# A change to a kernel

A Trainium2 kernel in raw Bass. Each change is traced through the code before it is run; then its result is given, and at the end why.

## The inputs

From the reference program:

~~~python
kernel_name = 'mk_seq_preln_d1_jaxref_r8_515cb0'
~~~

The reference program's inputs, by name, type and shape:

~~~text
L0_attn_x: float32 [8, 512, 256]
L0_attn_Wq: float32 [256, 256]
L0_attn_bq: float32 [256]
L0_attn_Wk: float32 [64, 256]
L0_attn_bk: float32 [64]
L0_attn_Wv: float32 [64, 256]
L0_attn_bv: float32 [64]
L0_attn_Wo: float32 [256, 256]
L0_attn_bo: float32 [256]
L0_ffn_gate_w: float32 [64, 256]
L0_ffn_gu_w: float32 [64, 128, 256]
L0_ffn_dp_w: float32 [64, 256, 64]
L0_ffn_sh_gate_w: float32 [64, 256]
L0_ffn_sh_up_w: float32 [64, 256]
L0_ffn_sh_down_w: float32 [256, 64]
L0_ffn_sh_gate1_w: float32 [1, 256]
~~~

## The kernel

This version passes the check below. Parts that the changes do not touch are left out, as marked.

~~~python
from contextlib import ExitStack
import numpy as np
import concourse.bass as bass
from concourse import mybir
F32 = mybir.dt.float32
F32R = mybir.dt.float32r
BF16 = mybir.dt.bfloat16
I32 = mybir.dt.int32
U32 = mybir.dt.uint32
ALU = mybir.AluOpType
ACT = mybir.ActivationFunctionType
AX = mybir.AxisListType
P = 128
BATCH, SEQ, D = 8, 512, 256
HEADS, KV_HEADS, HEAD_D = 16, 4, 16
KV_D = KV_HEADS * HEAD_D
QK_D = D + KV_D
QKV_D = D + 2 * KV_D
PAIRS_OF_HEADS = HEADS // 2
TILES = SEQ // P
TOKENS = BATCH * SEQ
ALL_TILES = TOKENS // P
KC = D // P
EXPERTS, INNER, TOP = 64, 64, 8
GU = 2 * INNER
# ... lines 26 to 33 stand in the diff
C_IDENT, C_MASK1, C_MASK2, C_TRI, C_PIDX = 0, P, 2 * P, 3 * P, 4 * P
C_COS = 5 * P
C_SIN = C_COS + TILES * 8
C_NSIN = C_SIN + TILES * 8
C_BQKV = C_NSIN + TILES * 8
C_BO = C_BQKV + QKV_D
C_BLK = C_BO + D
C_DSTC = C_BLK + BLOCKS
C_DIGIT = C_DSTC + ALL_TILES * TOP
C_END = C_DIGIT + 4
def held(value):
    return max(value, 0) if isinstance(value, int) else value
def build(nc, x, const, wqkv, wo, wroute, wgu, wdp, wshd, out):
    rows_d = nc.dram_tensor("rows_d", (BLOCKS * P, ROW), F32, kind="Internal").ap()
    res_d = nc.dram_tensor("res_d", (ROUTED, D), F32, kind="Internal").ap()
    x2_d = nc.dram_tensor("x2_d", (TOKENS, D + SHARED), F32, kind="Internal").ap()
    x_v = x.rearrange("b (t p) h -> (b t) p h", p=P)
    x2_v = x2_d.rearrange("(t p) h -> t p h", p=P)
    with ExitStack() as top:
        sem = lambda n: top.enter_context(nc.semaphore(n))
        ksb = lambda n, s, d: top.enter_context(nc.sbuf_tensor(n, s, d))
# ... lines 55 to 60 stand in the diff
        waits_met = sem("waits_met")
        with ExitStack() as ctx:
            sb = lambda n, s, d: ctx.enter_context(nc.sbuf_tensor(n, s, d))
            ps = lambda n, s: ctx.enter_context(nc.psum_tensor(n, s, F32))
            two = lambda n, s, d: [sb(f"{n}{k}", s, d) for k in range(2)]
            taken_up = [0]
            def room(*shape):
                at = taken_up[0]
                taken_up[0] += int(np.prod(shape))
# ... lines 70 to 85 left out
            ks = sb("ks", [P, KV_HEADS, 2, 4, 32], F32R)
# ... lines 87 to 96 left out
            blank = sb("blank", [P, ROW], F32)
# ... lines 98 to 112 left out
            pay = two("pay", [P, TILES, ROW], F32)
# ... lines 114 to 117 left out
            etop = sb("etop", [P, TILES, TOP], F32)
# ... lines 119 to 154 left out
            def blanks_for(b):
                blocks = (b + 1) * SEQ * TOP // P + EXPERTS - 1
                return min(BLANKS, -(-blocks // PIECE))
            UNIT = 5
            SLOTS = PAIRS_OF_HEADS * UNIT
# ... lines 160 to 163 left out
            def banks(h, par, t):
                first = isinstance(h, int) and h * 2 + par == 0
# ... lines 166 to 205 left out
            block = ctx.enter_context(nc.Block())
            @block.sync
            def _(sp):
                for t in range(TILES):
                    sp.dma_start(xin[:, t, :], x_v[t]).then_inc(s_x[t], 16)
                sp.dma_start(cst[:], const).then_inc(s_const, 16)
                sp.dma_start(wqkv_s[:], wqkv).then_inc(s_const, 16)
                sp.dma_start(wo_s[:], wo).then_inc(s_late, 16)
                sp.dma_start(wroute_s[:], wroute).then_inc(s_late, 16)
                sp.dma_start(shd_w[0:INNER, :], wshd).then_inc(s_late, 16)
                def pre(h, par, t, k):
                    tile = (h * 2 + par) * TILES + t
                    if k == -PRE_AT and not (isinstance(h, int) and h * 2 + par == 0):
                        sp.wait_ge(s_xn, held(tile - TILES + 1))
                        sp.dma_start(xin[:, t, :], x_v[bass.ds(tile, 1)].rearrange("a p h -> p (a h)")
                                     ).then_inc(s_x[t], 16)
                def post(h, par, t, k):
                    tile = (h * 2 + par) * TILES + t
                    if k == 0:
                        sp.wait_ge(s_xb, held(tile - 1))
                        sp.dma_start(xr[t % 2][:], x_v[bass.ds(tile, 1)].rearrange("a p h -> p (a h)")
                                     ).then_inc(s_xr[t % 2], 16)
                    if k == 7:
                        sp.wait_ge(s_x2, tile + 1)
                        sp.wait_ge(s_pre, tile + 1)
                        sp.dma_start(x2_v[bass.ds(tile, 1)].rearrange("a p h -> p (a h)"), x2[t % 2][:]
                                     ).then_inc(s_x2out[t % 2], 16)
                program(sp, {"pre": pre, "post": post})
                sp.wait_ge(s_x2out[0], 16 * ALL_TILES // 2)
                sp.wait_ge(s_x2out[1], 16 * ALL_TILES // 2)
# ... lines 236 to 243 stand in the diff
                pool.memset(taken[:], 0.0)
                pool.memset(ks[:].bitcast(F32), 0.0)
                for k in range(2):
                    pool.memset(v1[k][:], 0.0)
                    pool.memset(qs[k][:].bitcast(F32), 0.0)
# ... lines 249 to 253 left out
                for ab in range(2):
                    pool.memset(ks[:, :, ab, 3, ab:ab + 1].bitcast(F32), 1.0)
                    last = pool.memset(ks[:, :, ab, 3, ab + 2:ab + 3].bitcast(F32), 1.0)
                last.then_inc(s_memset, 1)
                pool.wait_ge(s_const, 32)
                def pre(h, par, t, k):
                    tile, u = (h * 2 + par) * TILES + t, t % 2
                    if k == 0:
                        pool.wait_ge(s_ln1, tile + 1)
                        pool.sem_inc(waits_met)
                        pool.tensor_scalar(rstd[u][:], mv[u][:, 1:2], EPS, None, ALU.add).then_inc(s_var1, 1)
# ... lines 265 to 274 left out
                def post(h, par, t, k):
# ... lines 276 to 280 left out
                    if k == 2:
                        pool.wait_ge(s_ln2, tile + 1)
                        pool.sem_inc(waits_met)
                        pool.tensor_scalar(rstd2[u][:], mv2[u][:, 1:2], EPS, None, ALU.add).then_inc(s_var2, 1)
                        pool.wait_ge(s_var2, tile + 1)
                        pool.tensor_tensor(rstd2[u][:], rstd2[u][:], minus_half[:], ALU.pow).then_inc(s_rstd2, 1)
                def route(h, par, k):
                    b = h * 2 + par
                    c = lambda k, n=1: col[:, k:k + n]
                    def chained(ins, step):
                        ins.then_inc(s_pool, 1)
                        pool.wait_ge(s_pool, b * STEPS + step)
                        pool.sem_inc(waits_met)
                    STEPS = 12
                    if k == 0:
# ... lines 296 to 299 left out
                        pool.tensor_copy(pay[par][:, :, C_DST:C_DST + TOP],
                                         cst[:, bass.ds(C_DSTC + b * (TILES * TOP), TILES * TOP)]
                                         .rearrange("p (t k) -> p t k", k=TOP))
                    if k == 2:
                        pool.wait_ge(s_cnt, b + 1)
                        pool.sem_inc(waits_met)
                        chained(pool.tensor_scalar(c(5), c(4), P / 2 - 0.5, 1.0 / P, ALU.add, ALU.mult), 1)
                        chained(pool.tensor_scalar(c(5), c(5), 2.0 ** 23, None, ALU.add), 2)
                        chained(pool.tensor_scalar(c(6), c(5), -(2.0 ** 23), float(P), ALU.add, ALU.mult), 3)
                        pool.tensor_tensor(c(7), c(6), c(1), ALU.subtract).then_inc(s_new, 1)
                        chained(pool.tensor_scalar(c(12), c(0), c(2), 1.0, ALU.add, ALU.add), 4)
# ... lines 311 to 317 stand in the diff
                        chained(pool.tensor_tensor(c(10), c(8), c(1), ALU.subtract), 6)
                        chained(pool.tensor_tensor(c(14), c(10), c(2), ALU.subtract), 7)
                        pool.tensor_tensor(diag[:], cst[0:EXPERTS, C_IDENT:C_IDENT + EXPERTS].unsqueeze(1)
                                           .to_broadcast([EXPERTS, 3, EXPERTS]),
                                           c(12, 3).unsqueeze(2).to_broadcast([EXPERTS, 3, EXPERTS]),
                                           ALU.mult).then_inc(s_diag, 1)
                        chained(pool.tensor_tensor(c(9), c(8), c(7), ALU.add), 8)
                        chained(pool.tensor_scalar(c(11), c(7), 0.0, c(14), ALU.is_gt, ALU.mult), 9)
                        chained(pool.tensor_tensor(c(2), c(2), c(11), ALU.add), 10)
                        chained(pool.tensor_copy(c(0), c(4)), 11)
                        chained(pool.tensor_copy(c(1), c(6)), 12)
                    if k == 11:
                        pool.wait_ge(s_slot, b + 1)
                        pool.sem_inc(waits_met)
                        pool.tensor_scalar(slot_i[par][:], slot_f[:], -1.0, None, ALU.add).then_inc(s_sloti, 1)
                def scatter(h, par, n):
                    b = h * 2 + par
                    if n == 0:
                        pool.wait_ge(s_sloti, b + 1)
                        pool.wait_ge(s_rw, b + 1)
                        pool.sem_inc(waits_met)
                        for piece in range(blanks_for(b) if isinstance(b, int) else BLANKS):
                            pool.wait_ge(s_blank[piece], 16)
                    t, k = divmod(n, TOP)
                    pool.indirect_dma_start(
                        rows_d, bass.IndirectOffsetOnAxis(ap=slot_i[par][:, t, k:k + 1], axis=0),
                        pay[par][:, t, :], None).then_inc(s_scat[par], 16)
# ... lines 345 to 348 left out
            def _(pe):
# ... lines 350 to 352 left out
                def pre(h, par, t, k):
                    tile, u = (h * 2 + par) * TILES + t, t % 2
                    psp, ago = banks(h, par, t)
                    if k == 2:
                        pe.wait_ge(s_xn, tile + 1)
                        pe.wait_ge(s_split, held(4 * (tile - ago + 1) - 1))
                        for c in range(KC):
                            last = pe.transpose(psp[:, 0, c * P:(c + 1) * P], xn[u][:, c * P:(c + 1) * P], ident)
                        last.then_inc(s_xnT_ps, 1)
                    if k == 3:
                        pe.wait_ge(s_xnT, tile + 1)
                        pe.wait_ge(s_split, held(4 * (tile - ago + 1)))
                        for c in range(KC):
                            last = pe.matmul(psp[:, 1, 0:QKV_D], xnT[u][:, c, :], wqkv_s[:, c, :],
                                             start=(c == 0), stop=(c == KC - 1))
                        last.then_inc(s_qkv_ps, 1)
                    if k in (9, 10):
# ... lines 370 to 374 left out
                        for half in range(2):
                            if k == 10:
                                pe.wait_ge(s_split, 4 * tile + half + 1)
                            for n in range(4):
                                last = pe.transpose(psp[:, half, n * P:(n + 1) * P].bitcast(F32R),
# ... lines 380 to 409 left out
                def max_up(h, par, p, beside):
# ... lines 411 to 414 left out
                    for i in range(TILES):
                        last = pe.transpose(ps1[:, 0, i * P:(i + 1) * P].bitcast(F32R), mt[p % 2][:, i, :], ident_r[:])
# ... lines 417 to 449 left out
                def pv(h, par, g, kt):
# ... lines 451 to 455 left out
                    for hh in range(4):
# ... lines 457 to 460 left out
                        last = pe.matmul(psv[32 * hh:32 * hh + 32, kt * P:SEQ], v1[par][:, kt, g, :], rhs,
# ... lines 462 to 464 left out
                def post(h, par, t, k):
                    b = h * 2 + par
                    tile, u = b * TILES + t, t % 2
                    if k == 0:
# ... lines 469 to 474 left out
                        for g in range(KV_HEADS):
                            last = pe.transpose(psq[:, g * P:(g + 1) * P], oT[par][:, g, t * P:(t + 1) * P], ident)
                        last.then_inc(s_o_ps, 1)
                    if k == 1:
                        pe.wait_ge(s_y, tile + 1)
                        for c in range(KC):
                            last = pe.transpose(psq[:, c * P:(c + 1) * P], yb[u][:, c * P:(c + 1) * P], ident)
                        last.then_inc(s_yT_ps, 1)
                    if k == 2:
                        pe.wait_ge(s_yT, tile + 1)
                        for c in range(KC):
                            last = pe.matmul(psq[:, 0:D], yT[u][:, c, :], wo_s[:, c, :],
                                             start=(c == 0), stop=(c == KC - 1))
                        last.then_inc(s_att_ps, 1)
                    if k == 5:
                        pe.wait_ge(s_x2n, tile + 1)
                        for c in range(KC):
                            last = pe.transpose(psq[:, c * P:(c + 1) * P], pay[par][:, t, c * P:(c + 1) * P], ident)
# ... lines 493 to 627 left out
            def _(dve):
# ... lines 629 to 636 left out
                def pre(h, par, t, k):
                    tile, u = (h * 2 + par) * TILES + t, t % 2
                    psp, _ = banks(h, par, t)
# ... lines 640 to 667 left out
                    if k == 8:
# ... lines 669 to 673 left out
                        for ab in range(2):
                            c = slice(16 * ab, 16 * ab + 16)
                            last = dve.tensor_tensor(ks[:, :, ab, 1, c], kf, ks[:, :, ab, 0, c], ALU.subtract)
# ... lines 677 to 743 left out
                def route(h, par, k):
# ... lines 745 to 754 left out
                    if k == 4:
# ... lines 756 to 758 left out
                        dve.tensor_tensor(col[:, 3:4], psq[0:EXPERTS, 1:2], col[:, 3:4], ALU.add).then_inc(s_base, 1)
# ... lines 760 to 767 left out
                    if k == 9:
# ... lines 769 to 773 left out
                        dve.tensor_tensor(place[:], place[:], wide(1), ALU.mult).then_inc(s_pl, 1)
                        dve.wait_ge(s_pl, 4 * b + 2)
                        dve.tensor_tensor(place[:], rank, place[:], ALU.add).then_inc(s_pl, 1)
                        dve.wait_ge(s_pl, 4 * b + 3)
                        dve.tensor_tensor(place[:], place[:], chosen[:], ALU.mult).then_inc(s_pl, 1)
                    if k == 10:
                        dve.wait_ge(s_pl, 4 * b + 4)
                        dve.sem_inc(waits_met)
                        for t in range(TILES):
                            last = dve.max(slot_f[:, t, :], place[:, t, :])
                        last.then_inc(s_slot, 1)
                program(dve, {"pre": pre, "main": main, "post": post, "route": route})
# ... lines 786 to 848 stand in the diff
                                  ALU.mult).then_inc(e_neg, 1)
                dve.wait_ge(e_own_ps, 1)
                dve.tensor_copy(owner[:], psA[:, 0, 0:BLOCKS]).then_inc(e_own, 1)
                dve.wait_ge(e_own, 1)
                dve.tensor_tensor(digits[:], owner[0:1, :].rearrange("o (w r) -> o w r", r=4),
                                  cst[0:1, C_DIGIT:C_END].unsqueeze(1).to_broadcast([1, BLOCKS // 4, 4]),
                                  ALU.mult).then_inc(e_words, 1)
                dve.wait_ge(e_words, 1)
# ... lines 857 to 920 stand in the diff
                pe.matmul(psA[:, 0, 0:BLOCKS], pidx_neg[:], taken[:], start=True, stop=True).then_inc(e_own_ps, 1)
# ... lines 922 to 1103 stand in the diff
    c[:, C_IDENT:C_IDENT + P] = np.eye(P)
    c[:, C_MASK1:C_MASK1 + P] = np.where(p[None, :] > p[:, None], MASKED, 0.0)
    c[:, C_MASK2:C_MASK2 + P] = np.where(p[:, None] > p[None, :], MASKED, 0.0)
    c[:, C_TRI:C_TRI + P] = p[:, None] < p[None, :]
    c[:, C_PIDX:C_PIDX + P] = p[:, None]
    i = np.arange(1, HEAD_D // 2 + 1, dtype=np.float32)
    thetas = np.float32(10000.0) ** (np.float32(-2.0) * (i - np.float32(1.0)) / np.float32(HEAD_D))
    ang = np.arange(1, SEQ + 1, dtype=np.float32)[:, None] * thetas.astype(np.float32)
    for at, table in ((C_COS, np.cos(ang)), (C_SIN, np.sin(ang)), (C_NSIN, -np.sin(ang))):
# ... lines 1113 to 1148 left out
~~~

## The check

Each version is built for the chip and then run in the instruction-level simulator with its race detector on. The run must end, and the outputs must be finite and agree with the reference within bounds. A version can fail by a data race, a semaphore race, a deadlock, NaN or inf, wrong values, a read of memory that it has not written, or a refusal by the build. The simulator fills memory that was never written with NaN and refuses most reads of bytes that still belong to an earlier tile.

## Change 1, to the kernel above

~~~diff
--- before.py
+++ after.py
@@ -26,8 +26,8 @@
 SHARED = 2 * INNER + 1
 ROUTED = TOKENS * TOP
 BLOCKS = ROUTED // P + EXPERTS
-ROW = D + 3 * TOP
-C_IDX, C_RW, C_DST = D, D + TOP, D + 2 * TOP
+ROW = D + 2 * TOP
+C_IDX, C_DST = D, D + TOP
 EPS = 1e-5
 MASKED = -1e30
 SKIP = 65536.0
@@ -55,6 +55,7 @@
         cst = ksb("cst", [P, C_END], F32)
         shd_w = ksb("shd_w", [P, D], F32)
         taken = ksb("taken", [EXPERTS, BLOCKS], F32)
+        rw_all = ksb("rw_all", [P, ALL_TILES * TOP], F32)
         ident = cst[:, C_IDENT:C_IDENT + P]
         wgu_s = ksb("wgu_s", [P, EXPERTS * KC * GU], F32)
         e_w = sem("weights_in")
@@ -236,8 +237,8 @@
             @block.gpsimd
             def _(pool):
                 pool.memset(blank[:, 0:C_IDX], 0.0)
-                pool.memset(blank[:, C_IDX:C_RW], -1.0)
-                pool.memset(blank[:, C_RW:ROW], 0.0)
+                pool.memset(blank[:, C_IDX:C_DST], -1.0)
+                pool.memset(blank[:, C_DST:ROW], 0.0)
                 pool.memset(ones_f[:], 1.0)
                 pool.memset(minus_half[:], -0.5)
                 pool.memset(col[:], 0.0)
@@ -311,7 +312,8 @@
                         chained(pool.tensor_scalar(c(13), c(1), c(2), 1.0, ALU.add, ALU.add), 5)
                     if k == 4:
                         pool.wait_ge(s_erec, b + 1)
-                        pool.tensor_tensor(pay[par][:, :, C_RW:C_RW + TOP], etop[:],
+                        pool.tensor_tensor(rw_all[:, bass.ds(b * (TILES * TOP), TILES * TOP)]
+                                           .rearrange("p (t k) -> p t k", k=TOP), etop[:],
                                            erec[:].to_broadcast([P, TILES, TOP]), ALU.mult).then_inc(s_rw, 1)
                     if k == 5:
                         pool.wait_ge(s_base, b + 1)
@@ -786,63 +788,88 @@
         with ExitStack() as ctx:
             sb = lambda n, s, d: ctx.enter_context(nc.sbuf_tensor(n, s, d))
             ps = lambda n, s: ctx.enter_context(nc.psum_tensor(n, s, F32))
-            wdp_s = sb("wdp_s", [P, EXPERTS * D], F32)
+            PAIRS = BLOCKS // 2
+            G, R, Y = 16, 4, 12
+            wdp_s = sb("wdp_s", [INNER, EXPERTS * D], F32)
             owner = sb("owner", [P, BLOCKS], F32)
             digits = sb("digits", [1, BLOCKS // 4, 4], F32)
             words_f = sb("words_f", [1, BLOCKS // 4], F32)
             words = sb("words", [1, BLOCKS // 4], I32)
             pidx_neg = sb("pidx_neg", [EXPERTS, P], F32)
-            G, R = 16, 4
             xg = sb("xg", [P, G, ROW], F32)
-            xT = sb("xT", [P, 2, KC, P], F32)
-            sg = sb("sg", [P, 2, INNER], F32)
-            inner = sb("inner", [P, 2, P], F32)
-            innerT = sb("innerT", [P, 2, P], F32)
-            y = sb("y", [P, G, D], F32)
+            xT = sb("xT", [P, 2, 2, KC, P], F32)
+            inner = sb("inner", [P, 2, 2, INNER], F32)
+            innerT = sb("innerT", [INNER, 2, 2, P], F32)
+            y = sb("y", [P, Y, D], F32)
             hit = sb("hit", [P, G // R, R, TOP], F32)
-            hits = sb("hits", [P, G // R, R, 2, TOP], F32)
-            picked = sb("picked", [P, G // R, R, 2], F32)
+            picked = sb("picked", [P, G // R, R], F32)
             dst_i = sb("dst_i", [P, G], I32)
+            yk = sb("yk", [P, 2, TOP, D], F32)
+            xs = sb("xs", [P, 2, D + SHARED], F32)
+            act_s = sb("act_s", [P, 2, INNER], F32)
+            half_t = sb("half_t", [P, 2, 1], F32)
+            sh = sb("sh", [P, 2, INNER], F32)
+            shT = sb("shT", [INNER, 2, P], F32)
+            acc = sb("acc", [P, 2, D], F32)
+            fin = sb("fin", [P, 2, D], F32)
             psA = ps("psA", [P, 2, SEQ])
             psB = ps("psB", [P, 2, SEQ])
-            psC = ps("psC", [P, 2, SEQ])
             psD = ps("psD", [P, 2, SEQ])
-            (e_wdp, e_zero_dve, e_zero, e_neg, e_own_ps, e_own, e_words, e_a_ps, e_a, e_b_ps, e_sg, e_in, e_c_ps, e_c, e_d_ps, e_d,
-             e_hit, e_hits, e_pick, e_dst) = [sem(n) for n in (
-                 "down_weights_in zeros_dve zeros pidx_negated owner_psum owner_ready words_ready xgT_psum xgT_ready gu_psum silu_ready "
+            psS = ps("psS", [P, SEQ])
+            psY = ps("psY", [P, SEQ])
+            (e_wdp, e_neg, e_own_ps, e_own, e_words, e_a_ps, e_a, e_b_ps, e_sg, e_in, e_c_ps, e_c, e_d_ps, e_d,
+             e_hit, e_hits, e_pick, e_dst, c_half, c_gate, c_sh, c_t_ps, c_t, c_y_ps, c_fin) = [sem(n) for n in (
+                 "down_weights_in pidx_negated owner_psum owner_ready words_ready xgT_psum xgT_ready gu_psum silu_ready "
                  "inner_ready innerT_psum innerT_ready down_psum yrow_ready hit_ready hits_ready picked_ready "
-                 "dst_ready").split()]
+                 "dst_ready shared_tanh shared_gate sh_ready shT_psum shT_ready shared_psum fin_ready").split()]
             e_x = [sem(f"xg_in{k}") for k in range(G)]
-            e_out = [sem(f"y_out{k}") for k in range(G)]
-            ROUNDS, TURN = BLOCKS // G, 3
+            e_out = [sem(f"y_out{k}") for k in range(Y)]
+            c_in = [sem(f"yk_in{k}") for k in range(2)]
+            c_out = [sem(f"fin_out{k}") for k in range(2)]
+            c_acc = [sem(f"sum_step{k}") for k in range(2)]
+            out_v = out.rearrange("b (t p) h -> (b t) p h", p=P)
+            rows_v = rows_d.rearrange("(j p) r -> j p r", p=P)
+            res_v = res_d.rearrange("(t p k) h -> t p (k h)", p=P, k=TOP)
+            STEPS = PAIRS + 4
+            LOADED_BEFORE, SUMMED_AFTER, SUM_STEPS = 20, 9, 4
+            def complete(tile):
+                return min(BLOCKS, (tile // TILES + 1) * SEQ * TOP // P + EXPERTS - 1)
+            def every(tile):
+                return 4 if tile // TILES == BATCH - 2 else 8
+            def load_turn(tile):
+                return complete(tile) + LOADED_BEFORE + every(tile) * (tile % TILES)
+            def sum_step(tile):
+                return (complete(tile) + every(tile) * (tile % TILES)) // 2 + SUMMED_AFTER
+            late_sums = [tile for tile in range(ALL_TILES) if sum_step(tile) + SUM_STEPS >= STEPS]
+            def tile_at(step):
+                return [(tile, step - sum_step(tile)) for tile in range(ALL_TILES)
+                        if tile not in late_sums and 0 <= step - sum_step(tile) <= SUM_STEPS]
             block = ctx.enter_context(nc.Block())
-            def rounds(eng, *stages):
-                def blocks(n, ks):
-                    for k in ks:
-                        for behind, stage in stages:
-                            back = k < behind
-                            if (isinstance(n, int) and not 0 <= n * G + k - behind < BLOCKS
-                                    and stage.__name__ != "load_offsets"):
-                                continue
-                            stage(n - 1 if back else n, (k - behind) % G)
-                blocks(0, range(G))
-                blocks(1, range(G))
-                with eng.Fori(0, (ROUNDS - 2) // TURN) as turn:
-                    for r in range(TURN):
-                        blocks(turn * TURN + (2 + r), range(G))
-                blocks(ROUNDS, range(max(behind for behind, _ in stages)))
             @block.sync
             def _(sp):
-                rows_v = rows_d.rearrange("(j p) r -> j p r", p=P)
-                def load(n, k):
-                    if isinstance(n, int) and n == 0 and k == 4:
-                        sp.dma_start(wdp_s[0:INNER, :], wdp).then_inc(e_wdp, 16)
-                    j = n * G + k
-                    sp.wait_ge(e_a_ps, held(j - G + 1))
-                    sp.wait_ge(e_in, held(j - G + 1))
-                    sp.dma_start(xg[:, k, :], rows_v[bass.ds(j, 1)].rearrange("a p r -> p (a r)")
-                                 ).then_inc(e_x[k], 16)
-                rounds(sp, (0, load))
+                def load_tile(tile):
+                    for n in range(Y):
+                        written = (complete(tile) - n + Y - 1) // Y
+                        sp.wait_ge(e_out[n], 16 * written)
+                    if tile >= 2:
+                        sp.wait_ge(c_acc[tile % 2], TOP * (tile // 2))
+                        sp.wait_ge(c_sh, tile - 1)
+                    sp.dma_start(yk[:, tile % 2].rearrange("p k h -> p (k h)"), res_v[tile]).then_inc(c_in[tile % 2], 16)
+                    sp.dma_start(xs[:, tile % 2], x2_v[tile]).then_inc(c_in[tile % 2], 16)
+                tile = 0
+                for j in range(BLOCKS):
+                    if j == 4:
+                        sp.dma_start(wdp_s[:], wdp).then_inc(e_wdp, 16)
+                    if j >= G:
+                        sp.wait_ge(e_a_ps, (j - G) // 2 + 1)
+                        sp.wait_ge(e_pick, (j - G) // R + 1)
+                    sp.dma_start(xg[:, j % G, :], rows_v[j]).then_inc(e_x[j % G], 16)
+                    while tile < ALL_TILES and load_turn(tile) <= j:
+                        load_tile(tile)
+                        tile += 1
+                while tile < ALL_TILES:
+                    load_tile(tile)
+                    tile += 1
             @block.vector
             def _(dve):
                 dve.tensor_scalar(pidx_neg[:], cst[0:EXPERTS, C_PIDX:C_PIDX + P], -1.0, None,
@@ -857,64 +884,149 @@
                 dve.tensor_reduce(words_f[:], digits[:], AX.X, ALU.add).then_inc(e_words, 1)
                 dve.wait_ge(e_words, 2)
                 dve.tensor_copy(words[:], words_f[:]).then_inc(e_words, 1)
-                dve.memset(wdp_s[INNER:P, EXPERTS * D // 2:EXPERTS * D], 0.0).then_inc(e_zero_dve, 1)
-                dve.wait_ge(e_zero, 1)
-                def pick(n, k):
-                    if k % R != 0:
-                        return
-                    j, m = n * G + k, k // R
-                    q = n * (G // R) + m
+                def pick(q):
+                    m, k = q % (G // R), q * R % G
                     for r in range(R):
-                        dve.wait_ge(e_x[k + r], 16 * (n + 1))
-                    own = owner[:, bass.ds(j, R)].unsqueeze(2).to_broadcast([P, R, TOP])
+                        dve.wait_ge(e_x[k + r], 16 * (q * R // G + 1))
+                    own = owner[:, q * R:q * R + R].unsqueeze(2).to_broadcast([P, R, TOP])
                     dve.tensor_tensor(hit[:, m], xg[:, k:k + R, C_IDX:C_IDX + TOP], own,
                                       ALU.is_equal).then_inc(e_hit, 1)
                     dve.wait_ge(e_hit, q + 1)
-                    dve.tensor_tensor(hits[:, m], xg[:, k:k + R, C_RW:C_RW + 2 * TOP].rearrange(
-                        "p r (a k) -> p r a k", a=2), hit[:, m].unsqueeze(2).to_broadcast([P, R, 2, TOP]),
-                        ALU.mult).then_inc(e_hits, 1)
+                    dve.tensor_tensor(hit[:, m], xg[:, k:k + R, C_DST:C_DST + TOP], hit[:, m],
+                                      ALU.mult).then_inc(e_hits, 1)
                     dve.wait_ge(e_hits, q + 1)
-                    dve.tensor_reduce(picked[:, m], hits[:, m], AX.X, ALU.add).then_inc(e_pick, 1)
-                def destine(n, k):
-                    if k % R != 0:
-                        return
-                    m = k // R
-                    dve.wait_ge(e_pick, n * (G // R) + m + 1)
-                    for r in range(R):
-                        dve.wait_ge(e_out[k + r], 16 * n)
-                    dve.tensor_scalar(dst_i[:, k:k + R], picked[:, m, :, 1], SKIP, None, ALU.add).then_inc(e_dst, 1)
-                def gated(n, k):
-                    j = n * G + k
-                    dve.wait_ge(e_sg, j + 1)
-                    dve.wait_ge(e_pick, n * (G // R) + k // R + 1)
-                    dve.wait_ge(e_c_ps, held(j - 1))
-                    dve.scalar_tensor_tensor(out=inner[:, k % 2, 0:INNER], in0=sg[:, k % 2, :],
-                                             scalar=picked[:, k // R, k % R, 0:1], in1=psB[:, k % 2, INNER:GU],
-                                             op0=ALU.mult, op1=ALU.mult).then_inc(e_in, 1)
-                def innerT_copy(n, k):
-                    j = n * G + k
-                    dve.wait_ge(e_c_ps, j + 1)
-                    dve.wait_ge(e_d_ps, held(j - 1))
-                    dve.tensor_copy(innerT[:, k % 2, :], psC[:, k % 2, 0:P]).then_inc(e_c, 1)
-                rounds(dve, (2, innerT_copy), (1, gated), (3, destine), (0, pick))
+                    dve.tensor_reduce(picked[:, m], hit[:, m], AX.X, ALU.add).then_inc(e_pick, 1)
+                def destine(q):
+                    k = q * R % G
+                    dve.wait_ge(e_pick, q + 1)
+                    if q * R >= G:
+                        for r in range(R):
+                            j = q * R + r - G
+                            dve.wait_ge(e_out[j % Y], 16 * (j // Y + 1))
+                    dve.tensor_scalar(dst_i[:, k:k + R], picked[:, q % (G // R)], SKIP, None,
+                                      ALU.add).then_inc(e_dst, 1)
+                def gated(i):
+                    dve.wait_ge(e_sg, i + 1)
+                    up = psB[:, i % 2, 0:2 * GU].rearrange("p (b u i) -> p b u i", b=2, u=2)[:, :, 1, :]
+                    dve.tensor_tensor(inner[:, i % 2], inner[:, i % 2], up, ALU.mult).then_inc(e_in, 1)
+                def innerT_copy(i):
+                    dve.wait_ge(e_c_ps, i + 1)
+                    if i >= 2:
+                        dve.wait_ge(e_d_ps, i - 1)
+                    dve.tensor_copy(innerT[:, i % 2], psB[0:INNER, i % 2, 2 * GU:2 * GU + 2 * P]
+                                    .rearrange("p (b n) -> p b n", b=2)).then_inc(e_c, 1)
+                def shared(tile):
+                    u = tile % 2
+                    dve.wait_ge(c_half, tile + 1)
+                    dve.tensor_scalar(half_t[:, u], half_t[:, u], 0.5, 0.5, ALU.mult, ALU.add).then_inc(c_gate, 1)
+                    dve.wait_ge(c_gate, tile + 1)
+                    if tile >= 2:
+                        dve.wait_ge(c_t_ps, tile - 1)
+                    dve.scalar_tensor_tensor(out=sh[:, u], in0=act_s[:, u], scalar=half_t[:, u],
+                                             in1=xs[:, u, D + INNER + 1:D + SHARED],
+                                             op0=ALU.mult, op1=ALU.mult).then_inc(c_sh, 1)
+                def add(tile, k):
+                    u = tile % 2
+                    if k == 0:
+                        dve.wait_ge(c_in[u], 32 * (tile // 2 + 1))
+                    else:
+                        dve.wait_ge(c_acc[u], TOP * (tile // 2) + k)
+                    at = tile * TOP + k
+                    dve.scalar_tensor_tensor(out=acc[:, u], in0=yk[:, u, k], scalar=rw_all[:, at:at + 1],
+                                             in1=xs[:, u, 0:D] if k == 0 else acc[:, u],
+                                             op0=ALU.mult, op1=ALU.add).then_inc(c_acc[u], 1)
+                def finish(tile):
+                    u = tile % 2
+                    dve.wait_ge(c_acc[u], TOP * (tile // 2 + 1))
+                    dve.wait_ge(c_y_ps, tile + 1)
+                    if tile >= 2:
+                        dve.wait_ge(c_out[u], 16 * (tile // 2))
+                    dve.tensor_tensor(fin[:, u], psY[:, 0:D], acc[:, u], ALU.add).then_inc(c_fin, 1)
+                pick(0)
+                destine(0)
+                for i in range(STEPS):
+                    if 0 <= i - 1 < PAIRS:
+                        gated(i - 1)
+                    if 0 <= i - 2 < PAIRS:
+                        innerT_copy(i - 2)
+                    if i % 2 == 1 and (i + 1) * 2 < BLOCKS:
+                        pick((i + 1) // 2)
+                        destine((i + 1) // 2)
+                    for tile, s in tile_at(i):
+                        if s == 0:
+                            shared(tile)
+                        if s < SUM_STEPS:
+                            add(tile, 2 * s)
+                            add(tile, 2 * s + 1)
+                        else:
+                            finish(tile)
+                for tile in late_sums:
+                    shared(tile)
+                    for k in range(TOP):
+                        add(tile, k)
+                    finish(tile)
             @block.scalar
             def _(act):
-                def xT_copy(n, k):
-                    j = n * G + k
-                    act.wait_ge(e_a_ps, j + 1)
-                    act.wait_ge(e_b_ps, held(j - 1))
-                    act.copy(xT[:, k % 2], psA[:, k % 2, 0:D].rearrange("p (k n) -> p k n", k=KC)).then_inc(e_a, 1)
-                def silu(n, k):
-                    j = n * G + k
-                    act.wait_ge(e_b_ps, j + 1)
-                    act.wait_ge(e_in, held(j - 1))
-                    act.activation(sg[:, k % 2, :], psB[:, k % 2, 0:INNER], ACT.Silu).then_inc(e_sg, 1)
-                def y_copy(n, k):
-                    j = n * G + k
-                    act.wait_ge(e_d_ps, j + 1)
-                    act.wait_ge(e_out[k], 16 * n)
-                    act.copy(y[:, k, :], psD[:, k % 2, 0:D]).then_inc(e_d, 1)
-                rounds(act, (0, xT_copy), (1, silu), (3, y_copy))
+                def xT_copy(i):
+                    act.wait_ge(e_a_ps, i + 1)
+                    if i >= 2:
+                        act.wait_ge(e_b_ps, i - 1)
+                    act.copy(xT[:, i % 2], psA[:, i % 2, :].rearrange("p (b k n) -> p b k n", b=2, k=KC)).then_inc(e_a, 1)
+                def silu(i):
+                    act.wait_ge(e_b_ps, i + 1)
+                    if i >= 2:
+                        act.wait_ge(e_c_ps, i - 1)
+                    gate = psB[:, i % 2, 0:2 * GU].rearrange("p (b u i) -> p b u i", b=2, u=2)[:, :, 0, :]
+                    act.activation(inner[:, i % 2], gate, ACT.Silu).then_inc(e_sg, 1)
+                def y_copy(i):
+                    act.wait_ge(e_d_ps, i + 1)
+                    for j in (2 * i, 2 * i + 1):
+                        if j >= Y:
+                            act.wait_ge(e_out[j % Y], 16 * (j // Y))
+                    act.copy(y[:, 2 * i % Y:2 * i % Y + 2, :].rearrange("p b h -> p (b h)"), psD[:, i % 2, :]).then_inc(e_d, 1)
+                def shared(tile):
+                    u = tile % 2
+                    act.wait_ge(c_in[u], 32 * (tile // 2 + 1))
+                    if tile >= 2:
+                        act.wait_ge(c_sh, tile - 1)
+                    act.activation(act_s[:, u], xs[:, u, D:D + INNER], ACT.Silu)
+                    act.activation(half_t[:, u], xs[:, u, D + INNER:D + INNER + 1], ACT.Tanh, scale=0.5).then_inc(c_half, 1)
+                def shT_copy(tile):
+                    u = tile % 2
+                    act.wait_ge(c_t_ps, tile + 1)
+                    if tile >= 2:
+                        act.wait_ge(c_y_ps, tile - 1)
+                    act.copy(shT[:, u], psS[0:INNER, 0:P]).then_inc(c_t, 1)
+                def store(tile):
+                    act.wait_ge(c_fin, tile + 1)
+                    act.dma_start(out_v[tile], fin[:, tile % 2, :]).then_inc(c_out[tile % 2], 16)
+                stored = 0
+                for i in range(STEPS):
+                    if i < PAIRS:
+                        xT_copy(i)
+                    if 0 <= i - 1 < PAIRS:
+                        silu(i - 1)
+                    if 0 <= i - 3 < PAIRS:
+                        y_copy(i - 3)
+                    for tile, s in tile_at(i):
+                        if s == 0:
+                            shared(tile)
+                        if s == 2:
+                            shT_copy(tile)
+                    while stored not in late_sums and sum_step(stored) + SUM_STEPS < i:
+                        store(stored)
+                        stored += 1
+                for tile in late_sums:
+                    shared(tile)
+                    shT_copy(tile)
+                    while stored < tile:
+                        store(stored)
+                        stored += 1
+                while stored < ALL_TILES:
+                    store(stored)
+                    stored += 1
+                for k in range(2):
+                    act.wait_ge(c_out[k], 16 * ALL_TILES // 2)
             @block.tensor
             def _(pe):
                 pe.wait_ge(e_neg, 1)
@@ -922,182 +1034,94 @@
                 pe.wait_ge(e_words, 3)
                 pe.wait_ge(e_w, 16 * 2 * TILES)
                 offsets = {}
-                def load_offsets(n, k):
-                    if k == 0:
-                        first = -1 if not isinstance(n, int) or n > 0 else 0
-                        count = (0 if isinstance(n, int) and n == ROUNDS else G // 4) - first
-                        _, values = nc.values_load_multi_w_load_instructions(
-                            words[0:1, bass.ds(n * (G // R) + first, count)], engines=(mybir.EngineType.PE,),
-                            min_val=0, max_val=EXPERTS ** 4 - 1)
-                        for w in range(count):
-                            for r in range(4):
-                                at = 6 * r - 8
-                                offsets[4 * (first + w) + r] = (
-                                    (values[w] >> at) & ((EXPERTS - 1) * D) if at > 0 else
-                                    (values[w] & ((EXPERTS - 1) << 6 * r)) * (1 << -at))
-                def turn_x(n, k):
-                    j = n * G + k
-                    pe.wait_ge(e_x[k], 16 * (n + 1))
-                    pe.wait_ge(e_a, held(j - 1))
-                    for c in range(KC):
-                        last = pe.transpose(psA[:, k % 2, c * P:(c + 1) * P], xg[:, k, c * P:(c + 1) * P], ident)
+                def load_offsets(j):
+                    _, values = nc.values_load_multi_w_load_instructions(
+                        words[0:1, j // 4:j // 4 + 4], engines=(mybir.EngineType.PE,), min_val=0, max_val=EXPERTS ** 4 - 1,
+                        skip_runtime_bounds_check_because="each word is four owners below 64 in base 64")
+                    for w in range(4):
+                        for r in range(4):
+                            at = 6 * r - 8
+                            offsets[j + 4 * w + r] = (
+                                (values[w] >> at) & ((EXPERTS - 1) * D) if at > 0 else
+                                (values[w] & ((EXPERTS - 1) << 6 * r)) * (1 << -at))
+                def turn_x(i):
+                    if i >= 2:
+                        pe.wait_ge(e_a, i - 1)
+                    for b in range(2):
+                        j = 2 * i + b
+                        pe.wait_ge(e_x[j % G], 16 * (j // G + 1))
+                        for c in range(KC):
+                            last = pe.transpose(psA[:, i % 2, (b * KC + c) * P:(b * KC + c + 1) * P],
+                                                xg[:, j % G, c * P:(c + 1) * P], ident)
                     last.then_inc(e_a_ps, 1)
-                def gate_up(n, k):
-                    j = n * G + k
-                    off = offsets[k - G if k >= G - 1 else k]
-                    pe.wait_ge(e_a, j + 1)
-                    pe.wait_ge(e_in, held(j - 1))
-                    for c in range(KC):
-                        last = pe.matmul(psB[:, k % 2, 0:GU], xT[:, k % 2, c, :], wgu_s[:, bass.ds(off + c * GU, GU)],
-                                         start=(c == 0), stop=(c == KC - 1))
+                def gate_up(i):
+                    pe.wait_ge(e_a, i + 1)
+                    if i >= 2:
+                        pe.wait_ge(e_c, i - 1)
+                    for b in range(2):
+                        off = offsets[2 * i + b]
+                        for c in range(KC):
+                            last = pe.matmul(psB[:, i % 2, b * GU:(b + 1) * GU], xT[:, i % 2, b, c, :],
+                                             wgu_s[:, bass.ds(off + c * GU, GU)], start=(c == 0), stop=(c == KC - 1))
                     last.then_inc(e_b_ps, 1)
-                def turn_inner(n, k):
-                    j = n * G + k
-                    pe.wait_ge(e_in, j + 1)
-                    pe.wait_ge(e_c, held(j - 1))
-                    pe.transpose(psC[:, k % 2, 0:P], inner[:, k % 2, :], ident).then_inc(e_c_ps, 1)
-                def down(n, k):
-                    j = n * G + k
-                    off = offsets[k - G if k >= G - 3 else k]
-                    if isinstance(n, int) and j == 0:
+                def turn_inner(i):
+                    pe.wait_ge(e_in, i + 1)
+                    for b in range(2):
+                        last = pe.transpose(psB[0:INNER, i % 2, 2 * GU + b * P:2 * GU + (b + 1) * P],
+                                            inner[:, i % 2, b, :], ident)
+                    last.then_inc(e_c_ps, 1)
+                def down(i):
+                    if i == 0:
                         pe.wait_ge(e_wdp, 16)
-                        pe.wait_ge(e_zero, 2)
-                        pe.wait_ge(e_zero_dve, 1)
-                    pe.wait_ge(e_c, j + 1)
-                    pe.wait_ge(e_d, held(j - 1))
-                    pe.matmul(psD[:, k % 2, 0:D], innerT[:, k % 2, :], wdp_s[:, bass.ds(off, D)],
-                              start=True, stop=True).then_inc(e_d_ps, 1)
-                rounds(pe, (0, load_offsets), (0, turn_x), (1, gate_up), (2, turn_inner), (3, down))
+                    pe.wait_ge(e_c, i + 1)
+                    if i >= 2:
+                        pe.wait_ge(e_d, i - 1)
+                    for b in range(2):
+                        off = offsets[2 * i + b]
+                        last = pe.matmul(psD[:, i % 2, b * D:(b + 1) * D], innerT[:, i % 2, b, :],
+                                         wdp_s[:, bass.ds(off, D)], start=True, stop=True)
+                    last.then_inc(e_d_ps, 1)
+                def turn_shared(tile):
+                    pe.wait_ge(c_sh, tile + 1)
+                    if tile >= 1:
+                        pe.wait_ge(c_t, tile)
+                    pe.transpose(psS[0:INNER, 0:P], sh[:, tile % 2, :], ident).then_inc(c_t_ps, 1)
+                def down_shared(tile):
+                    pe.wait_ge(c_t, tile + 1)
+                    if tile >= 1:
+                        pe.wait_ge(c_fin, tile)
+                    pe.matmul(psY[:, 0:D], shT[:, tile % 2, :], shd_w[0:INNER, :], start=True, stop=True).then_inc(c_y_ps, 1)
+                for i in range(STEPS):
+                    if i % 8 == 0 and i < PAIRS:
+                        load_offsets(2 * i)
+                    if i < PAIRS:
+                        turn_x(i)
+                    if 0 <= i - 1 < PAIRS:
+                        gate_up(i - 1)
+                    if 0 <= i - 2 < PAIRS:
+                        turn_inner(i - 2)
+                    if 0 <= i - 3 < PAIRS:
+                        down(i - 3)
+                    for tile, s in tile_at(i):
+                        if s == 1:
+                            turn_shared(tile)
+                        if s == 3:
+                            down_shared(tile)
+                for tile in late_sums:
+                    turn_shared(tile)
+                    down_shared(tile)
             @block.gpsimd
             def _(pool):
-                pool.memset(inner[:], 0.0).then_inc(e_zero, 1)
-                pool.wait_ge(e_zero, 1)
-                pool.memset(wdp_s[INNER:P, 0:EXPERTS * D // 2], 0.0).then_inc(e_zero, 1)
-                def scatter(n, k):
-                    j = n * G + k
-                    pool.wait_ge(e_dst, n * (G // R) + k // R + 1)
-                    pool.wait_ge(e_d, j + 1)
-                    pool.sem_inc(waits_met)
+                for j in range(BLOCKS):
+                    if j % R == 0:
+                        pool.wait_ge(e_dst, j // R + 1)
+                    if j % 2 == 0:
+                        pool.wait_ge(e_d, j // 2 + 1)
                     pool.indirect_dma_start(
-                        res_d, bass.IndirectOffsetOnAxis(ap=dst_i[:, k:k + 1], axis=0), y[:, k, :], None,
-                        bounds_check=ROUTED - 1, oob_is_err=False).then_inc(e_out[k], 16)
-                rounds(pool, (0, scatter))
-                for k in range(G):
-                    pool.wait_ge(e_out[k], 16 * ROUNDS)
-        with ExitStack() as ctx:
-            sb = lambda n, s, d: ctx.enter_context(nc.sbuf_tensor(n, s, d))
-            ps = lambda n, s: ctx.enter_context(nc.psum_tensor(n, s, F32))
-            R = 4
-            yk = sb("yk", [P, R, TOP, D], F32)
-            xs = sb("xs", [P, R, D + SHARED], F32)
-            sig = sb("sig", [P, 2, INNER + 1], F32)
-            prod = sb("prod", [P, 2, INNER], F32)
-            sh = sb("sh", [P, 2, P], F32)
-            shT = sb("shT", [P, 2, P], F32)
-            acc = sb("acc", [P, 2, D], F32)
-            fin = sb("fin", [P, 2, D], F32)
-            psS = ps("psS", [P, 2, SEQ])
-            psY = ps("psY", [P, 2, SEQ])
-            ON_PE = 2
-            (c_zero, c_sig, c_prod, c_sh, c_t_ps, c_t, c_y_ps, c_acc, c_fin) = [sem(n) for n in (
-                "zero_padding sigmoid_ready product_ready sh_ready shT_psum shT_ready added_psum sum_ready "
-                "fin_ready").split()]
-            c_in = [sem(f"yk_in{k}") for k in range(R)]
-            c_out = [sem(f"fin_out{k}") for k in range(2)]
-            block = ctx.enter_context(nc.Block())
-            def tiles(eng, *stages):
-                def some(n, ks):
-                    for k in ks:
-                        for behind, stage in stages:
-                            if not isinstance(n, int) or 0 <= n * R + k - behind < ALL_TILES:
-                                stage(n - 1 if k < behind else n, (k - behind) % R)
-                some(0, range(R))
-                with eng.Fori(1, ALL_TILES // R) as n:
-                    some(n, range(R))
-                some(ALL_TILES // R, range(max(behind for behind, _ in stages)))
-            @block.sync
-            def _(sp):
-                res_v = res_d.rearrange("(t p k) h -> t p k h", p=P, k=TOP)
-                def load(n, k):
-                    j = n * R + k
-                    sp.wait_ge(c_acc, held(j - R + 1))
-                    sp.wait_ge(c_y_ps, held(j - R + 1))
-                    sp.dma_start(yk[:, k], res_v[bass.ds(j, 1)].rearrange("a p k h -> p (a k) h")
-                                 ).then_inc(c_in[k], 16)
-                    sp.dma_start(xs[:, k], x2_v[bass.ds(j, 1)].rearrange("a p h -> p (a h)")
-                                 ).then_inc(c_in[k], 16)
-                tiles(sp, (0, load))
-            @block.gpsimd
-            def _(pool):
-                pool.memset(sh[:], 0.0).then_inc(c_zero, 1)
-                pool.wait_ge(c_zero, 1)
-                pool.memset(shT[:], 0.0).then_inc(c_zero, 1)
-            @block.scalar
-            def _(act):
-                out_v = out.rearrange("b (t p) h -> (b t) p h", p=P)
-                def sigmoid(n, k):
-                    j = n * R + k
-                    act.wait_ge(c_in[k], 32 * (n + 1))
-                    act.wait_ge(c_sh, held(j - 1))
-                    act.activation(sig[:, k % 2, :], xs[:, k, D:D + INNER + 1], ACT.Sigmoid).then_inc(c_sig, 1)
-                def shT_copy(n, k):
-                    j = n * R + k
-                    act.wait_ge(c_t_ps, j + 1)
-                    act.wait_ge(c_y_ps, held(j - 1))
-                    act.copy(shT[:, k % 2, :], psS[:, k % 2, 0:P]).then_inc(c_t, 1)
-                def store(n, k):
-                    j = n * R + k
-                    act.wait_ge(c_fin, j + 1)
-                    act.dma_start(out_v[bass.ds(j, 1)].rearrange("a p h -> p (a h)"), fin[:, k % 2, :]
-                                  ).then_inc(c_out[k % 2], 16)
-                tiles(act, (0, sigmoid), (1, shT_copy), (3, store))
-                for k in range(2):
-                    act.wait_ge(c_out[k], 16 * ALL_TILES // 2)
-            @block.tensor
-            def _(pe):
-                pe.wait_ge(c_zero, 2)
-                def turn(n, k):
-                    j = n * R + k
-                    pe.wait_ge(c_sh, j + 1)
-                    pe.wait_ge(c_t, held(j - 1))
-                    pe.transpose(psS[:, k % 2, 0:P], sh[:, k % 2, :], ident).then_inc(c_t_ps, 1)
-                def add(n, k):
-                    j = n * R + k
-                    pe.wait_ge(c_in[k], 32 * (n + 1))
-                    pe.wait_ge(c_fin, held(j - 1))
-                    at = psY[:, k % 2, 0:D]
-                    pe.matmul(at, ident, xs[:, k, 0:D], start=True, stop=False)
-                    for c in range(ON_PE):
-                        pe.matmul(at, ident, yk[:, k, c, :], start=False, stop=False)
-                    pe.wait_ge(c_t, j + 1)
-                    pe.matmul(at, shT[:, k % 2, :], shd_w[:], start=False, stop=True).then_inc(c_y_ps, 1)
-                tiles(pe, (1, turn), (2, add))
-            @block.vector
-            def _(dve):
-                dve.wait_ge(c_zero, 2)
-                def gated(n, k):
-                    j = n * R + k
-                    dve.wait_ge(c_in[k], 32 * (n + 1))
-                    dve.tensor_tensor(prod[:, k % 2, :], xs[:, k, D:D + INNER], xs[:, k, D + INNER + 1:D + SHARED],
-                                      ALU.mult).then_inc(c_prod, 1)
-                    dve.wait_ge(c_prod, j + 1)
-                    dve.wait_ge(c_sig, j + 1)
-                    dve.wait_ge(c_t_ps, held(j - 1))
-                    dve.scalar_tensor_tensor(out=sh[:, k % 2, 0:INNER], in0=sig[:, k % 2, 0:INNER],
-                                             scalar=sig[:, k % 2, INNER:INNER + 1], in1=prod[:, k % 2, :],
-                                             op0=ALU.mult, op1=ALU.mult).then_inc(c_sh, 1)
-                def total(n, k):
-                    dve.wait_ge(c_in[k], 32 * (n + 1))
-                    dve.tensor_reduce(acc[:, k % 2, :], yk[:, k, ON_PE:TOP].rearrange("p k h -> p h k"), AX.X,
-                                      ALU.add).then_inc(c_acc, 1)
-                def finish(n, k):
-                    j = n * R + k
-                    dve.wait_ge(c_acc, j + 1)
-                    dve.wait_ge(c_y_ps, j + 1)
-                    dve.wait_ge(c_out[k % 2], held(16 * (n * 2 + k // 2)))
-                    dve.tensor_tensor(fin[:, k % 2, :], psY[:, k % 2, 0:D], acc[:, k % 2, :], ALU.add
-                                      ).then_inc(c_fin, 1)
-                tiles(dve, (0, gated), (2, finish), (1, total))
+                        res_d, bass.IndirectOffsetOnAxis(ap=dst_i[:, j % G:j % G + 1], axis=0), y[:, j % Y, :], None,
+                        bounds_check=ROUTED - 1, oob_is_err=False).then_inc(e_out[j % Y], 16)
+                for n in range(Y):
+                    pool.wait_ge(e_out[n], 16 * ((BLOCKS - n + Y - 1) // Y))
 def constants():
     c = np.zeros((P, C_END), np.float32)
     p = np.arange(P)
~~~

### Trace

1. Hunks, in order.
 - Constants: `ROW` 280→272, `C_RW` gone, `C_DST = D + TOP`.
 - Kept tensor `rw_all` [128, 256] F32, 1024 bytes per partition.
 - `blank` memsets follow the new columns.
 - `route` k==4 writes `rw_all` instead of `pay`.
 - Phase two: blocks go in pairs, unrolled. `xT`, `inner`, `innerT`, `y` (12 slots), `picked`, `wdp_s` reshaped. Final sum moved in with `yk`, `xs`, `act_s`, `half_t`, `sh`, `shT`, `acc`, `fin`, `psS`, `psY`. `psC`, padding memsets and the third Block removed.
 - `sync`, `vector`, `scalar`, `tensor`, `gpsimd` programs rewritten; `waits_met` gone from the last scatter.

2. Space. `C_END` = 640+96+384+256+320+256+4 = 1956, so `cst` is 7824 bytes. Kept: 7824+1024+1280+1024+65536 = 76688. Phase two: `wdp_s` 65536, owner group 3712, `xg` 17408, `xT` 4096, `inner` 1024, `innerT` 2048, `y` 12288, `hit`/`picked`/`dst_i` 640, `yk` 16384, `xs` 3080, `act_s`+`half_t`+`sh` 1032, `shT` 1024, `acc`+`fin` 4096; sum 132368. Total 209056. The Trainium skill's SBUF page leaves about 208 KiB, so about 3,700 bytes remain, enough for up to 32 bytes of padding on each tensor. Phase one grows by 1024−256−32 = 736 bytes; its full list is left out.

3. PSUM: `psA`, `psB`, `psD` two banks each, `psS`, `psY` one each: 8 banks, exactly full. Semaphores: 25 names for 25 variables, plus 16+12+2+2+2; fewer than the 67 before.

4. Is `rw_all` written as it is read? Batch b writes columns 32b to 32b+31 as (t, k). `add` reads `tile * TOP + k`; tile = 4b+t gives the same column. Each column is written once in phase one, and the read is in the next Block. The old weight multiplied `inner` before a linear down projection; multiplying the row afterwards is equal. The `s_rw` increment remains for the wait in `scatter`.

5. Picking. For a hit, `hit` becomes dst; the reduce gives it and `SKIP` is added as before. A blank row has index −1, giving 65536, above `ROUTED - 1` = 32767, skipped. The in-place multiply waits `e_hit`, the reduce waits `e_hits`. `pick(q+4)` rewrites the slot after `destine(q)` waited for `e_pick`.

6. Pair pipeline on PSUM. `psB[:, i%2]` holds gate/up in columns 0:256 and transposes in 256:512, one bank. `gate_up(i)` waits `e_c` ≥ i−1, so `innerT_copy(i-2)` is done, which follows silu, gated and the transpose of i−2. `turn_inner(i)` waits `e_in` ≥ i+1, after both readers. A second start=True in the bank clears only bits, and block 0's sum is already complete. `xT` is guarded by `e_b_ps`, `inner` by `e_c_ps`, `innerT` by `e_d_ps`, `psA` by `e_a`, `psD` by `e_d`. Contraction over 64 needs no zero padding: `wdp_s` and `innerT` have 64 partitions.

7. Can two DMAs fill one `e_out` count? Scatter j+12 follows `e_d`, whose `y_copy` waited `e_out[j%12]` ≥ 16*((j+12)//12), so j has landed. `dst_i` slot reuse waits for scatter j−16. `e_x[k]`: load j+16 waits `e_a_ps` and `e_pick`, past both waiters. `c_in[u]`: the next pair of loads follows `c_acc` and `c_sh`, past the waits of ACT and DVE.

8. Does `load_tile` read `res_d` too soon? Batch 0: complete = 95. `written` counts blocks below 95 with j%12 = n. Sum of ceilings is at most 32(b+1)+63, so every row of the batch is in those blocks. Batch 7: 319, also the maximum. Later scatters write rows of other tokens, disjoint from the rows being loaded.

9. Can SP block itself? Tile 2 loads at j=131 and needs tile 0's adds, steps 56 to 59; DVE step 59 runs `pick(30)`, blocks up to 123. Tile 4, at 147, needs tile 2's adds up to step 67, `pick(34)`, up to 139. Tight end: tile 26 loads at 287+20+8 = 315; tile 24's adds are steps 152–155 and step 155 runs `pick(78)`, blocks 312–315; block 315 is issued just before `load_tile`. Tile 27 at 319 needs tile 25's adds up to step 157, `pick(79)`, 316–319, all issued. Exact, yet closed.

10. Can ACT block on `c_in`? Tile 0's `shared` is at step 56; its load needs pair 47, `y_copy` at ACT step 50, and j=115 needs `e_a_ps` ≥ 50. Tile 26's is at ACT step 156; its load needs DVE step 155, which needs silu(154) at ACT step 155. No cycle.

11. `acc[u]` reuse: tiles 24 and 26 meet at step 156. `tile_at` lists tile 24 first, so `finish(24)` is issued before `add(26, 0)`, and `shared(26)` between them waits `c_gate` ≥ 27, raised by a DVE instruction issued after `finish(24)`; tiles 25 and 27 likewise at 158. `finish(24)` waits `c_y_ps` ≥ 25 from PE step 155.

12. Late sums: sum_step(27) = 158, +4 = 162 < 164; sum_step(28) = 168, late. Store 27 happens at step 163. `finish(30)` needs store 28, issued in ACT's tile 29 turn after `shT_copy(29)`, which needs only `shared(29)` and `turn_shared(29)`. `finish(31)` needs store 29, in the tile 30 turn. `load_tile(30)` needs tile 28's adds. It drains.

13. Shared branch: silu(g)·up·(0.5·tanh(0.5x)+0.5) equals the old sigmoid form. `act_s` has no increment, but the tanh behind it on ACT's strict FIFO carries `c_half`. `half_t`'s in-place write is waited through `c_gate`; its next write and `act_s`'s wait `c_sh`. `fin` waits `c_out`; `psY` waits `c_fin`; `psS` waits `c_t`.

14. Offsets: 20 loads of four words; `down(5)` uses the first group after the second is loaded, through held Python values of distinct loads. How registers are shared is not printed. The removed `waits_met` increment: phase one already has an indirect DMA directly behind the `s_blank` waits, so that form builds.

15. The forecast is a pass. The riskiest access is the read of `res_v[tile]` beside running scatters, closed by `sp.wait_ge(e_out[n], 16 * written)`; the tightest schedule is tile 26 at j=315, closed by block 315 being issued first. Residual risk lies in phase one space and PE registers.

Verdict before the run: it passes the check (chance of passing: 82 in 100).

### Result

The version passed the check. It also gave the right result on a Trainium2 chip.

## Why change 1 passed

A near version deadlocked:

~~~text
DeadlockException: Deadlock detected!
simulate(): machine quiescent with 7 timeline(s) still parked — deadlock:
  Core 0: DVE waits for an instruction of its own.
  The program has branches, so an instruction said to be still to come may never run.
  Core 0: DVE is stuck at I-14829 (TensorScalarPtr, kernel.py:934): sum_step (Sem213) is 199 and must be >= 201. DVE I-14829 (TensorScalarPtr, kernel.py:934) would add 1, but DVE is stuck at it; 56 more instructions would add to it.
[cut]
~~~

From that version to this one (the hunks that bear on the fault; 2 others are left out):

~~~diff
--- before.py
+++ after.py
@@ -819,12 +819,13 @@
             psY = ps("psY", [P, SEQ])
             (e_wdp, e_neg, e_own_ps, e_own, e_words, e_a_ps, e_a, e_b_ps, e_sg, e_in, e_c_ps, e_c, e_d_ps, e_d,
-             e_hit, e_hits, e_pick, e_dst, c_silu, c_half, c_sh, c_t_ps, c_t, c_y_ps, c_acc, c_fin) = [sem(n) for n in (
+             e_hit, e_hits, e_pick, e_dst, c_half, c_gate, c_sh, c_t_ps, c_t, c_y_ps, c_fin) = [sem(n) for n in (
                  "down_weights_in pidx_negated owner_psum owner_ready words_ready xgT_psum xgT_ready gu_psum silu_ready "
                  "inner_ready innerT_psum innerT_ready down_psum yrow_ready hit_ready hits_ready picked_ready "
-                 "dst_ready shared_silu shared_gate sh_ready shT_psum shT_ready shared_psum sum_step fin_ready").split()]
+                 "dst_ready shared_tanh shared_gate sh_ready shT_psum shT_ready shared_psum fin_ready").split()]
             e_x = [sem(f"xg_in{k}") for k in range(G)]
             e_out = [sem(f"y_out{k}") for k in range(Y)]
             c_in = [sem(f"yk_in{k}") for k in range(2)]
             c_out = [sem(f"fin_out{k}") for k in range(2)]
+            c_acc = [sem(f"sum_step{k}") for k in range(2)]
             out_v = out.rearrange("b (t p) h -> (b t) p h", p=P)
             rows_v = rows_d.rearrange("(j p) r -> j p r", p=P)
@@ -852,5 +853,5 @@
                         sp.wait_ge(e_out[n], 16 * written)
                     if tile >= 2:
-                        sp.wait_ge(c_acc, TOP * (tile - 1))
+                        sp.wait_ge(c_acc[tile % 2], TOP * (tile // 2))
                         sp.wait_ge(c_sh, tile - 1)
                     sp.dma_start(yk[:, tile % 2].rearrange("p k h -> p (k h)"), res_v[tile]).then_inc(c_in[tile % 2], 16)
@@ -930,12 +931,12 @@
                         dve.wait_ge(c_in[u], 32 * (tile // 2 + 1))
                     else:
-                        dve.wait_ge(c_acc, TOP * tile + k)
+                        dve.wait_ge(c_acc[u], TOP * (tile // 2) + k)
                     at = tile * TOP + k
                     dve.scalar_tensor_tensor(out=acc[:, u], in0=yk[:, u, k], scalar=rw_all[:, at:at + 1],
                                              in1=xs[:, u, 0:D] if k == 0 else acc[:, u],
-                                             op0=ALU.mult, op1=ALU.add).then_inc(c_acc, 1)
+                                             op0=ALU.mult, op1=ALU.add).then_inc(c_acc[u], 1)
                 def finish(tile):
                     u = tile % 2
-                    dve.wait_ge(c_acc, TOP * (tile + 1))
+                    dve.wait_ge(c_acc[u], TOP * (tile // 2 + 1))
                     dve.wait_ge(c_y_ps, tile + 1)
                     if tile >= 2:
~~~

The easiest place to break is where two tile sums overlap on DVE. `every(tile)` returns 4 for tiles 24 to 27, so `sum_step` gives 152, 154, 156, 158, while each sum's adds take four steps. Step 154 therefore runs two adds of tile 24, then `add(25, 0)` and `add(25, 1)`.

The near version counted every add on one `c_acc` and waited for `TOP * tile + k`. By that point tile 24 has made six adds: 192 + 6 = 198. `add(25, 0)` makes 199. `add(25, 1)` waits for 200 + 1 = 201, but the two missing increments are tile 24's last adds, later on the same in-order queue. The message shows exactly this: `sum_step` "is 199 and must be >= 201", DVE waiting on itself. All sums make 256 increments, so 57 were missing: the stuck one and the "56 more".

The passing code keeps one counter per parity, `dve.wait_ge(c_acc[u], TOP * (tile // 2) + k)`. Tile 25 counts only odd tiles: 96 + 1 = 97 after its first add. Tiles of one parity do not interleave: tile 24 adds in steps 152 to 155, tile 26 starts in 156. The wait in `finish` and SP's wait `TOP * (tile // 2)` follow the same count. The rule, that a queue cannot pass a wait fed only by its own later instructions, is in the message and the code.

The trace in hindsight. The forecast was right. Step 11 comes nearest: it places tiles 24 and 26 at step 156, which keeps the parities apart. It never put values on the `c_acc` waits where tiles 24 and 25 interleave at step 154, so the decisive risk was closed only in part.

Step 12 is false in "needs only `shared(29)` and `turn_shared(29)`": `shT_copy(29)` also waits for `c_y_ps` >= 28, met by `down_shared(27)` at PE step 161.

Step 14 leaned on unprinted register handling, and step 2 left phase one's total open. The result settles both doubts: the kernel built, ran and gave right values on the chip. Step 15 ranked the `res_v[tile]` read as riskiest; the near run points to the add counter.

To carry over. When a software pipeline lets two items' step chains overlap on one in-order engine, list the instructions of an overlapping step and count each semaphore wait. A counter whose waits are in item order stalls there when a wait needs an increment that comes later on the same queue; giving each interleaved chain its own counter, as here, avoids it.
